# A change to a kernel

A Trainium2 kernel in raw Bass. Each change is traced through the code before it is run; then its result is given, and at the end why.

## The inputs

The reference program's inputs, by name, type and shape:

~~~text
L0_attn_hidden_states: float32 [32, 256, 128]
L0_attn_Wq: float32 [128, 128]
L0_attn_bq: float32 [128]
L0_attn_Wk: float32 [128, 128]
L0_attn_bk: float32 [128]
L0_attn_Wv: float32 [128, 128]
L0_attn_bv: float32 [128]
L0_attn_rel_bias: float32 [32, 16]
L0_ffn_w_up: float32 [512, 128]
L0_ffn_w_down: float32 [128, 512]
L1_attn_w_attn: float32 [128, 384]
L1_attn_b_attn: float32 [384]
L1_attn_w_proj: float32 [128, 128]
L1_attn_b_proj: float32 [128]
L1_ffn_Wr: float32 [128, 8]
L1_ffn_W1: float32 [8, 128, 512]
L1_ffn_b1: float32 [8, 512]
L1_ffn_W2: float32 [8, 512, 128]
L1_ffn_b2: float32 [8, 128]
L2_attn_W_in: float32 [512, 128]
L2_attn_conv_w: float32 [256, 1, 4]
L2_attn_conv_b: float32 [256]
L2_attn_W_x: float32 [96, 256]
L2_attn_W_dt: float32 [256, 64]
L2_attn_b_dt: float32 [256]
L2_attn_log_A: float32 [256, 16]
L2_attn_D_param: float32 [256]
L2_attn_W_out: float32 [128, 256]
L2_attn_ln_w: float32 [128]
L2_attn_ln_b: float32 [128]
L2_ffn_router_weight: float32 [32, 128]
L2_ffn_e_score_bias: float32 [32]
L2_ffn_gate_up_proj: float32 [32, 128, 128]
L2_ffn_down_proj: float32 [32, 128, 64]
L2_ffn_shared_gate_w: float32 [128, 128]
L2_ffn_shared_up_w: float32 [128, 128]
L2_ffn_shared_down_w: float32 [128, 128]
L3_attn_Wz: float32 [128, 128]
L3_attn_bz: float32 [128]
L3_attn_Wh: float32 [128, 128]
L3_attn_bh: float32 [128]
L3_attn_swish_beta: float32 []
L3_attn_ln_gamma: float32 [128]
L3_attn_ln_beta: float32 [128]
L3_ffn_U1: float32 [128, 32]
L3_ffn_V1: float32 [32, 512]
L3_ffn_b1: float32 [512]
L3_ffn_U2: float32 [512, 32]
L3_ffn_V2: float32 [32, 128]
L3_ffn_b2: float32 [128]
~~~

## The kernel

This version passes the check below. Parts that the changes do not touch are left out, as marked.

~~~python
import math
from contextlib import ExitStack
import numpy as np
import concourse.bass as bass
from concourse import mybir
F32 = mybir.dt.float32
BF16 = mybir.dt.bfloat16
HOST_BF16 = mybir.dt.np(BF16)
ALU = mybir.AluOpType
ACT = mybir.ActivationFunctionType
AX = mybir.AxisListType
P = 128
B, S, D = 32, 256, 128
TILES = B * S // P
TB = S // P
H, DH = 16, 8
EPS = 1e-5
def wait(eng, sem, value):
    if not isinstance(value, int) or value > 0:
        eng.wait_ge(sem, value)
def waits(eng, *pairs):
    pairs = [(sem, v if isinstance(v, int) else eng.snap(v)) for sem, v in pairs]
    for sem, v in pairs:
        wait(eng, sem, v)
# ... lines 25 to 28 left out
    def sb(self, name, shape, dt=F32):
        return self.ctx.enter_context(self.nc.sbuf_tensor(f"{self.name}_{name}", shape, dt))
# ... lines 31 to 39 left out
def norm_factors(nc, res, name, then=None):
    st, mean, rstd, rstd2 = res["stats"], res["mean"], res["rstd"], res["rstd2"]
    with ExitStack() as ctx:
        sc = Scope(nc, ctx, name)
# ... lines 44 to 85 left out
def straight(eng, step, n, lead, back=0):
# ... lines 87 to 91 left out
ATT_BUF, ATT_PARTS = 4, 3
def attention_buffers(nc, ctx, a):
    sc = Scope(nc, ctx, "att")
    held = {"Qp": [sc.sb(f"Qp{i}", [P, H, S], BF16) for i in range(ATT_BUF)],
            "Kp": [sc.sb(f"Kp{i}", [P, H, S], BF16) for i in range(ATT_BUF)],
            "V": [sc.sb(f"V{i}", [P, TB, H, 32]) for i in range(ATT_BUF)],
            "wu": sc.sb("wu", [P, 4, P]), "wd": sc.sb("wd", [P, 4, P])}
    shapes = {"wqkv": [P, 3, P], "bqk": [P, 2], "bv": [P, P], "wproj": [P, P], "bproj": [1, P]}
    held["second"] = {n: sc.sb(n, shape) for n, shape in shapes.items()}
    held["second"].update({n: sc.sb(n, [P, P], BF16) for n in ("maskq", "maskk")})
    held["sources"] = {"wqkv": a["L1_qkv"], "bqk": a["L1_bqk"], "bv": a["L1_bv"], "wproj": a["L1_attn_w_proj"],
                       "bproj": a["L1_bproj"], "maskq": a["c_maskq"], "maskk": a["c_maskk"]}
    held["second_loaded"] = sc.sem("second_loaded")
    return held
# ... lines 106 to 112 stand in the diff
    K0Q, K1Q = S, (P if causal else S)
    with ExitStack() as ctx:
        sc = Scope(nc, ctx, name)
        bqs = sc.sb("bqs", [P, 1])
        if causal:
            wqkv, bqk, bv, wproj, bproj, maskq, maskk = (
                held["second"][n] for n in "wqkv bqk bv wproj bproj maskq maskk".split())
        else:
            wqkv, bqk, bv = sc.sb("wqkv", [P, 3, P]), sc.sb("bqk", [P, 2]), sc.sb("bv", [P, P])
        xn = [sc.sb(f"xn{i}", [P, TB, D]) for i in range(2)]
        xnT = sc.sb("xnT", [P, S])
        qk32 = sc.sb("qk32", [P, 2 * S])
# ... lines 125 to 130 stand in the diff
        probs = sc.sb("Pr", [P, NP, 2 * S])
        Pr = [probs[:, i] for i in range(NP)]
        FROM = S - BAND
        osb = [sc.sb(f"osb{i}", [P, S]) for i in range(2)]
        rc = [sc.sb(f"rc{i}", [P, TB, 4]) for i in range(2)]
        prod = [sc.sb(f"prod{i}", [P, TB, 4, DH]) for i in range(2)]
        Sx = [sc.ps(f"Sx{i}", [P, 2 * S]) for i in range(2)]
        SA = [sc.ps(f"SA{i}", [P, 2 * S]) for i in range(2)]
        SB = sc.ps("SB", [P, 2 * S])
# ... lines 140 to 143 left out
        if causal:
# ... lines 145 to 147 left out
            bpart = [sc.sb(f"bpart{i}", [1, P], BF16) for i in range(NPART)]
            bparts, onesb = sc.sb("bparts", [NPART, P], BF16), sc.sb("onesb", [NPART, P], BF16)
        else:
            bmax = sc.sb("bmax", [P, H, BAND], BF16)
            bexp = sc.sb("bexp", [P, NPART, H, BAND], BF16)
            flip = sc.sb("flip", [P, P], BF16)
            band = sc.sb("band", [P, H, BAND])
            tmp, dif, var, nvar = (sc.sb(n, [P, TILES]) for n in ("tmp", "dif", "var", "nvar"))
# ... lines 156 to 162 stand in the diff
        LATE = 4
        BANDS = [range(h, min(h + 3, H)) for h in range(0, H, 3)]
        def slot(b, j):
            return (b + 2, j - LATE) if j >= LATE else (b + 1, j + 8 - LATE)
        SLOTS = 2 * NPART + 2
        packing = [nc.dram_tensor(f"{name}_packing{i}", [SLOTS, DH, H, S], BF16, kind="Internal").ap()
                   for i in range(2)]
        ROWS3 = NPART * DH
        ident, identb = res["ident"], res["identb"]
# ... lines 172 to 174 left out
        else:
# ... lines 176 to 179 left out
            bias = BiasSetup(nc, sc, w, bmax, bexp, BAND, [Sx[0], Sx[1], SA[0]], probs)
        def pair(bank, wd):
            return bank[:, 0:2 * wd].rearrange("p (u q) -> p u q", u=2)
        with nc.Block() as block:
            @block.sync
            def _(sp):
                def part_of_x(i):
                    t = slice(i * FIRST, (i + 1) * FIRST)
                    sp.dma_start(x[:, t], x_rows[:, t]).then_inc(x_in[i], 16)
                def constants(k, sem):
                    sp.wait_ge(s["k_cleared"], k + 1)
                    sp.dma_start(Kp[k][MROW:MROW + 2], w["krows"][0:2]).then_inc(sem, 16)
                    sp.dma_start(Kp[k][CROW:CROW + 6], w["krows"][2:8]).then_inc(sem, 16)
# ... lines 193 to 198 stand in the diff
                else:
# ... lines 200 to 205 stand in the diff
                        sp.dma_start(dst[:], w[n]).then_inc(s["tern_loaded"], 16)
                def step(b, k, a, x_, m, c, p):
                    if a:
                        kb = (k + 3) % BUF
                        dram = packing[kb % 2]
                        if not causal and b <= 0:
                            sp.wait_ge(s["cleared"], kb + 1)
                            sp.wait_ge(s["k_cleared"], kb + 1)
                        if causal and b == -1:
                            sp.wait_ge(s["bsplit"], 5)
                            for i in range(NPART):
                                sp.dma_start(bparts[i:i + 1], bpart[i][:]).then_inc(s["bplaced"], 16)
                        wait(sp, s["split_done"], b + 4)
                        sp.dma_start(dram[0:2 * NPART].rearrange("n e h q -> (e h) n q"),
                                     parts[:].rearrange("p c i q -> p (c i) q")).then_inc(s["written"], 16)
                        sp.dma_start(dram[2 * NPART:SLOTS].rearrange("n e h q -> (e h) n q"),
                                     parts[:, 1, 0:2, :]).then_inc(s["written"], 16)
# ... lines 223 to 228 stand in the diff
                                .then_inc(s["packed"], 16)
                            sp.dma_start(Kp[kb][r], dram[NPART + j:2 * NPART + j].rearrange("n e h q -> (n e) h q"))\
# ... lines 231 to 236 stand in the diff
                        constants(2, s["late_consts"])
                        constants(3, s["late_consts"])
                    if not causal and b == 4:
                        for n, t in held["second"].items():
                            sp.dma_start(t[:], held["sources"][n]).then_inc(held["second_loaded"], 16)
                run_steps(sp, step)
            @block.gpsimd
            def _(g):
                def clear():
                    for k in range(BUF):
# ... lines 247 to 251 left out
                        nc.gpsimd.memset(V[k][:, :, :, DH:DH + 1], 1.0).then_inc(s["ones"], 1)
# ... lines 253 to 273 left out
                def step(b, k, a, x_, m, c, p):
# ... lines 275 to 278 left out
                    bb = b + 3
                    wait(g, s["written"], 32 * bb)
                    wait(g, s["first_part"], bb + 1)
                    q2, r2 = (t[:].rearrange("p (c q) -> p c q", c=2) for t in (qk32, rest))
                    for out in (r2, parts[:, :, 1, :]):
# ... lines 284 to 289 stand in the diff
                run_steps(g, step)
            @block.scalar
            def _(act):
                if not causal:
                    bias.load(act)
                    act.dma_start(ident[:], res["ident_in"]).then_inc(s["idents"], 16)
                    act.dma_start(identb[:], res["identb_in"]).then_inc(s["idents"], 16)
# ... lines 297 to 313 left out
                def project(bb):
                    wait(act, s["xn_used"], bb + 1)
                    wait(act, s["v_mm"], bb)
                    nc.scalar.activation(xnT[:], TURN[:, 0:S], ACT.Copy).then_inc(s["xt_ready"], 1)
                def split(bb):
                    wait(act, s["qk_mm"], bb + 1)
                    wait(act, s["split_done"], bb)
                    wait(act, s["written"], 32 * bb)
# ... lines 322 to 325 left out
                    wait(act, s["qk_ev"], 2 * bb + 2)
                    nc.scalar.activation(parts[:, :, 0, :], qk32[:].rearrange("p (c q) -> p c q", c=2), ACT.Copy)\
                        .then_inc(s["first_part"], 1)
                def evac(b, c):
                    wait(act, s["pv_done"], 16 * b + 4 * c + 4)
                    wait(act, s["ot_mm"], 4 * b + c - 1)
                    nc.scalar.activation(osb[c % 2][:], O[c % 2][:, 0:S], ACT.Copy).then_inc(s["o_ev"], 1)
                def step(b, k, a, x_, m, c, p):
                    for j in range(8):
                        if c:
                            at = 2 * j % NP
                            wait(act, s["pv_done"], 16 * b + 2 * j + 2 - NP)
                            wait(act, s["sa_mm"] if causal else s["biased"], 8 * b + j + 1)
                            nc.scalar.activation(probs[:, at:at + 2, 0:K0Q], pair(SA[j % 2], K0Q), ACT.Exp)\
                                .then_inc(s["ea_done"], 1)
                            wait(act, s["sb_mm"], 8 * b + j + 1)
                            nc.scalar.activation(probs[:, at:at + 2, K0Q:K0Q + K1Q], pair(SB, K1Q), ACT.Exp)\
                                .then_inc(s["eb_done"], 1)
                        if m and j == LATE + 1:
                            kb = (k + 1) % BUF
                            wait(act, s["mt_mm"], b + 2)
                            wait(act, s["mpacked"], 16 * (b + 1))
                            nc.scalar.activation(mrow[kb % 2][:], mps[0:2 * H, :], ACT.Copy).then_inc(s["mrow_ready"], 1)
                            wait(act, s["mrow_ready"], b + 2)
                            act.dma_start(Qp[kb][MROW:MROW + 2, :, :], mrow[kb % 2][:, :]).then_inc(s["mpacked"], 16)
# ... lines 351 to 370 left out
            def _(v):
# ... lines 372 to 401 left out
                def split_bproj():
# ... lines 403 to 405 left out
                    nc.vector.tensor_tensor(brest[:], bproj[:], bpart[0][:], ALU.subtract).then_inc(s["bsplit"], 1)
                    v.wait_ge(s["bsplit"], 3)
# ... lines 408 to 413 stand in the diff
                if not causal:
                    nc.vector.memset(res["ones"][:], 1.0)
# ... lines 416 to 419 left out
                def finish(b, k, c):
# ... lines 421 to 424 left out
                    nc.vector.reciprocal(rc[q][:], o4[:, :, :, DH]).then_inc(s["cseq"], 1)
                    wait(v, s["cseq"], n + 1)
                    for t in range(TB):
                        dst = y[k % 2][:, t, 32 * c:32 * c + 32].rearrange("p (h e) -> p h e", h=4) if causal \
# ... lines 429 to 437 left out
                def add_band(b, j):
                    v.wait_ge(s["sa_mm"], 8 * b + j + 1)
                    near = pair(SA[j % 2], K0Q)[:, :, 0:BAND]
                    nc.vector.tensor_tensor(near, near, band[:, 2 * j:2 * j + 2], ALU.add).then_inc(s["biased"], 1)
                def split_maxima(bb, kb):
                    wait(v, s["red_done"], 16 * bb + 16)
                    wait(v, s["mt_mm"], bb - 1)
                    mp = mparts[kb]
                    nc.vector.tensor_scalar(mp[:, :, 0], Mx[kb][:], -1.0, None, ALU.mult).then_inc(s["mseq"], 1)
                    wait(v, s["mseq"], bb + 1)
                    nc.vector.scalar_tensor_tensor(out=mp[:, :, 1], in0=Mx[kb][:], scalar=-1.0, in1=mp[:, :, 0],
                                                   op0=ALU.mult, op1=ALU.subtract).then_inc(s["mp_ready"], 1)
                def step(b, k, a, x_, m, c, p):
                    if a:
                        bb = b + 3
                        wait(v, s["xn_used"], bb - 1)
# ... lines 454 to 458 left out
                    if not causal and b == -3:
                        bias.split(v)
                        v.wait_ge(s["ones"], BUF)
# ... lines 462 to 470 left out
                    for j in range(8):
                        bb, jj = slot(b, j)
                        if not causal and b == -1 and j == LATE:
                            for g, hs in enumerate(BANDS):
                                v.wait_ge(s["band_mm"], g + 1)
                                nc.vector.tensor_copy(band[:, hs[0]:hs[-1] + 1].rearrange("p h q -> p (h q)"),
                                                      SA[g % 2][:, 0:len(hs) * BAND]).then_inc(s["band_ev"], 1)
                            v.wait_ge(s["band_ev"], len(BANDS))
                        if c and not causal:
                            if j == 0:
                                add_band(b, 0)
# ... lines 482 to 493 stand in the diff
                        if c and j % 2 == 1 and j > 1:
                            finish(b, k, (j - 3) // 2)
                        if p and j == 1:
                            finish(b - 1, k + 3, 3)
                            if not causal:
                                wait(v, s["fin"], 4 * b)
                                for t in range(TB):
                                    nc.vector.bn_stats(stats[:, TB * (b - 1) + t, :], x[:, TB * (b - 1) + t, :])
                        if a and j == 5:
                            bb = b + 3
                            wait(v, s["v_mm"], bb + 1)
                            wait(v, s["pv_done"], 16 * (bb - 3))
                            for t in range(TB):
                                nc.vector.tensor_tensor(
                                    V[(k + 3) % BUF][:, t, :, 0:DH],
                                    TURN[:, t * P:t * P + P].rearrange("p (h e) -> p h e", h=H),
                                    bv[:].rearrange("p (h e) -> p h e", h=H), ALU.add).then_inc(s["v_ready"], 1)
                        if causal and p and j == 7:
                            wait(v, s["pr_mm"], b)
                            xs = x[:, bass.ds(TB * (b - 1), TB), :]
                            nc.vector.tensor_tensor(xs, xs, TURN[:, 0:S].rearrange("p (t d) -> p t d", t=TB), ALU.add)\
                                .then_inc(s["pr_done"], 1)
                            wait(v, s["pr_done"], b + 1)
                            for t in range(TB):
                                nc.vector.bn_stats(stats[:, TB * (b - 1) + t, :], x[:, TB * (b - 1) + t, :])
                run_steps(v, step)
            @block.tensor
            def _(pe):
                if not causal:
# ... lines 523 to 545 stand in the diff
                    Q, K, h0 = Qp[k], Kp[k], 2 * j
                    both = pair(SA[j % 2], K0Q)
                    wait(pe, s["ea_done"], 8 * b + j - 1)
                    for u in range(2):
                        last = nc.tensor.matmul(both[:, u], K[:, h0 + u, 0:P], Q[:, h0 + u, :],
                                                start=(u == 0), stop=(u == 1 and not causal))
                    if causal:
                        last = nc.tensor.matmul(both[:, :, 0:P], identb[:],
                                                maskk[:].unsqueeze(1).to_broadcast([P, 2, P]), start=False, stop=True)
                    last.then_inc(s["sa_mm"], 1)
                def scores_far(b, k, j):
                    Q, K, h0 = Qp[k], Kp[k], 2 * j
                    both = pair(SB, K1Q)
                    wait(pe, s["eb_done"], 8 * b + j)
# ... lines 560 to 569 left out
                    last.then_inc(s["sb_mm"], 1)
                def values(b, k, c):
                    wait(pe, s["o_ev"], 4 * b + c - 1)
                    wait(pe, s["cseq"], 3 * (4 * b + c - 1))
                    wait(pe, s["ea_done"], 8 * b + 2 * c + 2)
                    wait(pe, s["eb_done"], 8 * b + 2 * c + 2)
# ... lines 576 to 579 left out
                    for i in range(4):
                        h, r = 4 * c + i, 32 * i
                        nc.tensor.matmul(O[c % 2][r:r + 32, S - K1Q:S], V[k][:, 1, h, :],
                                         Pr[h % NP][:, K0Q:K0Q + K1Q], start=False, stop=True)\
                            .then_inc(s["pv_done"], 1)
# ... lines 585 to 589 left out
                uses = {"T": (3, "xt_ready", 1), "K": (3, "qk_ev", 2), "Y": (-1, "yt_ev", 1),
                        "M": (1, "mrow_ready", 1), "V": (3, "v_ready", 2), "R": (-1, "pr_done", 1)}
                order = [u for u in uses if causal or u not in "YR"]
                def claim(use, b):
                    at = order.index(use)
                    for n, u in enumerate(order):
                        off, sem, times = uses[u]
                        done = b + off + (1 if n < at else 0)
# ... lines 598 to 606 stand in the diff
                        if c:
                            if j == 0:
                                scores_near(b, k, 0)
# ... lines 610 to 612 left out
                        if m and j == LATE + 1:
                            wait(pe, s["mp_ready"], b + 2)
# ... lines 615 to 619 left out
                            last.then_inc(s["mt_mm"], 1)
# ... lines 621 to 626 left out
                        if causal and p and j == 7:
                            wait(pe, s["yt_ev"], b)
                            wait(pe, s["bplaced"], NPART * 16)
                            claim("R", b)
                            for t in range(TB):
                                nc.tensor.matmul(TURN[:, t * P:t * P + P], yT[:, t * P:t * P + P], wproj[:],
                                                 start=True, stop=False)
                                last = nc.tensor.matmul(TURN[:, t * P:t * P + P], onesb[:], bparts[:],
# ... lines 635 to 642 stand in the diff
                        if not causal and b == -2 and j == 0:
                            pe.wait_ge(s["abs_done"], 2)
                            nc.tensor.matmul(SA[1][:, 0:2], res["ones"][:], total[:], start=True, stop=True)\
                                .then_inc(s["shares_mm"], 1)
                        if not causal and b == -1 and j == LATE:
                            pe.wait_ge(s["thr_ready"], 2)
                            pe.wait_ge(bias.band_placed, NPART * 16)
                            for g, hs in enumerate(BANDS):
                                wait(pe, s["band_ev"], g - 1)
                                for i in range(NPART):
                                    last = nc.tensor.matmul(
                                        SA[g % 2][:, 0:len(hs) * BAND].rearrange("p (h q) -> p h q", q=BAND),
                                        flip[:], bexp[:, i, hs[0]:hs[-1] + 1, :],
# ... lines 656 to 664 stand in the diff
                                last = nc.tensor.matmul(TURN[:, t * P:t * P + P], xnT[:, t * P:t * P + P],
                                                        wqkv[:, 2, :], start=True, stop=True)
                            last.then_inc(s["v_mm"], 1)
                        if c and j % 2 == 0 and j:
                            values(b, k, j // 2 - 1)
                        if p and j == 0:
                            values(b - 1, (k + 3) % BUF, 3)
                        if a and j == 0:
                            wait(pe, s["xn_ready"], 2 * bb + 2)
# ... lines 674 to 677 left out
                        if a and j == 1:
                            wait(pe, s["xt_ready"], bb + 1)
# ... lines 680 to 689 left out
def run_steps(eng, step):
    for b in range(-3, B + 1):
        step(b, b % 4, b + 3 < B, 0 <= b + 2 < B, 0 <= b + 1 < B, 0 <= b < B, b >= 1)
class BiasSetup:
    def __init__(self, nc, sc, w, bmax, bexp, BAND, banks, scratch):
        self.nc, self.w, self.bmax, self.bexp, self.BAND = nc, w, bmax, bexp, BAND
        self.NPART, self.N = NPART, N = 3, 512
        self.rel = sc.sb("rel", [32, H])
# ... lines 698 to 704 stand in the diff
        (self.loaded, self.made, self.got, self.seq, self.stored, self.placed, self.band_placed, self.crows_stored) = (
            sc.sem("bias_" + n) for n in "loaded made got seq stored placed band_placed crows_stored".split())
        self.LP = [bank[0:H, :] for bank in banks]
    def load(self, eng):
        eng.dma_start(self.rel[:], self.w["rel"]).then_inc(self.loaded, 16)
        eng.dma_start(self.hot, self.w["hot"]).then_inc(self.loaded, 16)
    def store(self, sp):
        NPART, N, lparts = self.NPART, self.N, self.lparts
        sp.wait_ge(self.seq, 5)
        sp.dma_start(self.lines.rearrange("i h n -> h i n"), lparts[:]).then_inc(self.stored, 16)
        for i in range(NPART):
            sp.dma_start(self.crows_by_part[:, i].rearrange("c h q -> h c q"),
                         lparts[:, i, 2 * N:3 * N].rearrange("h (c q) -> h c q", c=2)).then_inc(self.crows_stored, 16)
    def place(self, eng):
        N = self.N
# ... lines 720 to 725 stand in the diff
    def look_up(self, pe):
        pe.wait_ge(self.loaded, 32)
        for i in range(3):
            self.nc.tensor.matmul(self.LP[i], self.rel[:], self.hot[:, i, :], start=True, stop=True)\
                .then_inc(self.made, 1)
    def copy_lines(self, act):
        N, line = self.N, self.line
# ... lines 733 to 735 left out
    def split(self, v):
        N, line, lrest, lparts, seq = self.N, self.line, self.lrest, self.lparts, self.seq
        vector = self.nc.vector
        v.wait_ge(self.got, 3)
        vector.tensor_copy(lparts[:, 0], line[:]).then_inc(seq, 1)
        v.wait_ge(seq, 1)
        vector.tensor_tensor(lrest[:], line[:], lparts[:, 0], ALU.subtract).then_inc(seq, 1)
        v.wait_ge(seq, 2)
        vector.tensor_copy(lparts[:, 1], lrest[:]).then_inc(seq, 1)
        v.wait_ge(seq, 3)
        vector.tensor_tensor(line[:], lrest[:], lparts[:, 1], ALU.subtract).then_inc(seq, 1)
        v.wait_ge(seq, 4)
        vector.tensor_copy(lparts[:, 2], line[:]).then_inc(seq, 1)
# ... lines 749 to 751 left out
def attention_constants():
    bf = HOST_BF16
    n = 512
    hot = np.zeros((32, 3, n), np.float32)
    for c in range(2 * S - 1):
        hot[bucket(c - (S - 1)), 0, c] += 1.0
        hot[bucket((S - 1) - c), 1, c] += 1.0
    hot[31, 0:2, 0:2 * S - 1] -= 1.0
    hot[31, 2, 0:S] = 1.0
    hot[0, 2, S:S + P] = 1.0
    hot[31, 2, S + P:2 * S] = 1.0
    krows = np.zeros((8, H, S), bf)
# ... lines 764 to 772 stand in the diff
    for t in range(G):
        nc.vector.tensor_scalar(out[:, t], res["x"][:, G * g + t], res["mean"][:, bass.ds(G * g + t, 1)],
                                rstd[:, bass.ds(G * g + t, 1)], ALU.subtract, ALU.mult).then_inc(inc, 1)
# ... lines 776 to 778 left out
def ternary_ffn(nc, res, name):
# ... lines 780 to 782 left out
    with ExitStack() as ctx:
        sc = Scope(nc, ctx, name)
        wu, wd = res["held"]["wu"], res["held"]["wd"]
# ... lines 786 to 792 left out
        T = sc.ps("T", [P, GT])
# ... lines 794 to 842 left out
        def _(act):
            def step(g, k, on):
                if on(2):
                    wait(act, xn_used, g + 3)
                    wait(act, up_mm, C * (g + 1))
                    nc.scalar.activation(xnT[k][:], T[:], ACT.Copy).then_inc(xt_ready, 1)
# ... lines 849 to 888 left out
    sc = res["scope"]
    tiles = {n: sc.sb(f"{name}_{n}", *(shape if isinstance(shape, tuple) else (shape,))) for n, shape in shapes.items()}
    loaded = sc.sem(f"{name}_loaded")
    def load(sp, only=None):
# ... lines 893 to 895 left out
    res[name] = (tiles, loaded, 16 * len(tiles))
# ... lines 897 to 912 left out
def lowrank_ffn(nc, res, name, out):
    x, ident = res["x"], res["ident"]
    C, R = 4, 32
    held, loaded, LOADS = res["low"]
    u1, v1, u2, v2, b1, b2 = (held[n] for n in ("u1", "v1", "u2", "v2", "b1", "b2"))
    norm_factors(nc, res, name + "n")
    with ExitStack() as ctx:
        sc = Scope(nc, ctx, name)
# ... lines 921 to 924 left out
        T, PP, QQ = (sc.ps(n, [P, GT]) for n in ("T", "PP", "QQ"))
# ... lines 926 to 931 left out
        def _(sp):
            rows = out.rearrange("b (t p) d -> p (b t) d", p=P)
            for g in range(GROUPS):
                sp.wait_ge(added, g + 1)
                sp.dma_start(rows[:, G * g:G * g + G], x[:, G * g:G * g + G]).then_inc(stored, 16)
# ... lines 937 to 965 left out
        def _(act):
            act.wait_ge(loaded, LOADS)
            def step(g, k, on):
                if on(2):
                    wait(act, xn_used, g + 3)
                    wait(act, p_mm, g + 2)
                    nc.scalar.activation(xnT[:], T[:], ACT.Copy).then_inc(xt_ready, 1)
                if on(1):
                    wait(act, up_mm, g + 2)
                    wait(act, q_mm, g)
                    for c in range(C):
                        nc.scalar.activation(hT[(k + 1) % 2][:, c], U[c][:], ACT.Gelu_apprx_tanh,
                                             bias=b1[:, c:c + 1]).then_inc(gelu, 1)
# ... lines 979 to 1013 left out
def expert_choice(nc, res, name, w, load_next):
    x, ident = res["x"], res["ident"]
    E, C = 8, 4
    N = TILES * P
    K = 2 * N // E
    ROW = D + E
    A = K // P
# ... lines 1021 to 1027 left out
    with ExitStack() as outer:
# ... lines 1029 to 1032 left out
        iota, slot = so.sb("iota", [TILES, K]), so.sb("slot", [P, A])
        crow, span = so.sb("crow", [TILES, E, P + 3], BF16), so.sb("span", [TILES, E, 2])
        big, copied = so.sem("big"), so.sem("copied")
        same, prior, tcol = so.sb("same", [P, P]), so.sb("prior", [P, P]), so.sb("tcol", [TILES, 1])
        small = so.sem("small")
        def loads(sp):
            for dst, src in ((same, "same"), (prior, "before"), (tcol, "tcol")):
                sp.dma_start(dst[:], w[src]).then_inc(small, 16)
        def late_loads(sp):
            sp.dma_start(sum_v, x[:]).then_inc(copied, 16)
            for dst, src in ((w1, "w1"), (w2, "w2"), (b1, "b1"), (b2, "b2"), (iota, "iota"), (slot, "slot")):
                sp.dma_start(dst[:], w[src]).then_inc(big, 16)
        router_scores(nc, res, so, name, w, wts, E, loads, late_loads, rows_v)
        choose(nc, res, name, wts, E, K, crow, span, rows_v, (same, prior, tcol, small))
        with ExitStack() as ctx:
# ... lines 1048 to 1054 left out
            hot = [sc.sb(f"hot{i}", [TILES, GT], BF16) for i in range(2)]
            skip, cnt, at = sc.sb("skip", [P, G]), sc.sb("cnt", [P, G]), sc.sb("at", [P, G])
# ... lines 1057 to 1061 left out
            T = sc.ps("T", [P, GT])
# ... lines 1063 to 1070 left out
            res["back"] = [(lo, hi, res["scope"].sem(f"back{lo}")) for lo, hi in ((0, G), (G, 16), (16, 32), (32, 48), (48, TILES))]
# ... lines 1072 to 1074 left out
            def _(sp):
# ... lines 1076 to 1081 left out
                for lo, hi, back in res["back"]:
                    sp.dma_start(x[:, lo:hi], sum_v[:, lo:hi]).then_inc(back, 16)
# ... lines 1084 to 1169 left out
            def _(act):
# ... lines 1171 to 1174 left out
                def gelus(n):
                    e = n // QUARTERS
                    wait(act, down_mm, n - 1)
                    for c in range(C):
                        act.wait_ge(up_mm, n * C + c + 1)
                        nc.scalar.activation(hT[n % 2][:, c], U[c % 2][:], ACT.Gelu,
                                             bias=b1[:, e, c:c + 1]).then_inc(gelu, 1)
# ... lines 1182 to 1187 left out
            def _(pe):
# ... lines 1189 to 1203 left out
                def up(n):
# ... lines 1205 to 1210 left out
                def down(n):
# ... lines 1212 to 1240 left out
def router_scores(nc, res, so, name, w, wts, E, loads, late_loads, keep):
    x, ident = res["x"], res["ident"]
    with ExitStack() as ctx:
        sc = Scope(nc, ctx, name + "r")
# ... lines 1245 to 1250 left out
        T = [sc.ps(f"T{i}", [P, GT]) for i in range(2)]
# ... lines 1252 to 1320 left out
        sc = Scope(nc, ctx, name + "c")
        same, before, tcol, loaded = held
# ... lines 1323 to 1331 left out
        tiles = TILES // BL
# ... lines 1333 to 1419 left out
def choose_constants():
    r = np.arange(P)
    same = (r[:, None] % 8 == r[None, :] % 8)
    before = same & (r[:, None] < r[None, :])
    k = np.arange(2 * TILES * P // 8, dtype=np.float32)
    return {"iota": np.tile(k, (TILES, 1)), "slot": k.reshape(-1, P).T, "tcol": k[:TILES].reshape(TILES, 1),
            "same": same.astype(np.float32), "before": before.astype(np.float32)}
def routed_and_recurrence(nc, res, name, load_next):
    x, ident = res["x"], res["ident"]
    E, PAIRS, TOP = 32, 16, 6
    NQ = PAIRS + 1
    norm_factors(nc, res, name + "n")
    with ExitStack() as ctx:
        sc = Scope(nc, ctx, name)
        held, loaded, LOADS = res["routed"]
        wr, bias, fresh, wg, wu, wd = (held[n] for n in "wr bias fresh wg wu wd".split())
# ... lines 1436 to 1455 left out
        X = sc.ps("X", [P, GT])
# ... lines 1457 to 1459 left out
        crows = nc.dram_tensor(name + "_crows", [2, E, GT], F32, kind="Internal").ap()
# ... lines 1461 to 1615 left out
                    nc.vector.tensor_tensor(sg[k][:], sg[k][:], UB[k][:], ALU.mult).then_inc(s["mseq"], 1)
# ... lines 1617 to 1709 left out
        def _(pe):
# ... lines 1711 to 1730 left out
            def up(g, j, q):
# ... lines 1732 to 1788 left out
def state_space(nc, res, name, load_next):
    x, ident = res["x"], res["ident"]
    NB, N, CH = GT // S, 16, 2
    with ExitStack() as ctx:
        sc = Scope(nc, ctx, name)
        held, loaded, LOADS = res["state"]
        win, wk, wdl, wbc, wdt, wout = (held[n] for n in "win cw wdl wbc wdt wout".split())
        cbias, bdt, dpar, lnw, lnb, la, sel = (held[n] for n in "cbias bdt dpar lnw lnb la sel".split())
        A = sc.sb("A", [P, CH, N])
# ... lines 1798 to 1807 left out
        dtl, bf, br = sc.sb("dtl", [P, GT]), sc.sb("bf", [P, GT]), sc.sb("br", [P, GT])
# ... lines 1809 to 1916 left out
        def _(act):
# ... lines 1918 to 1922 left out
            def first():
# ... lines 1924 to 1931 left out
                nc.scalar.activation(xnp[:, :, 3:PADW], M[:].rearrange("p (b s) -> p b s", b=NB), ACT.Identity,
                                     bias=lnb[:], scale=lnw[:]).then_inc(s["m_read"], 1)
# ... lines 1934 to 1961 left out
            def front(g, k, n):
                b, j = g + 1, (k + 1) % 2
                if n == 0:
# ... lines 1965 to 1967 left out
                    for t in range(G):
                        at = b * G + t
                        nc.scalar.activation(xn[:, t], x[:, at], ACT.Identity, bias=shift[:, at:at + 1],
                                             scale=res["rstd2"][:, at:at + 1]).then_inc(s["xn_ready"], 1)
                if n == 1:
                    wait(act, s["f_mm"], U * b + 1)
                    nc.scalar.activation(xnp[:, :, 3:PADW], M[:].rearrange("p (b s) -> p b s", b=NB), ACT.Identity,
                                         bias=lnb[:], scale=lnw[:]).then_inc(s["m_read"], 1)
                if n in (3, 5):
# ... lines 1977 to 1979 left out
                    nc.scalar.activation(u[j][:, c], M[:], ACT.Identity, bias=cbias[:, c:c + 1]).then_inc(s["m_read"], 1)
# ... lines 1981 to 1992 left out
                if n in (9, 10):
# ... lines 1994 to 1996 left out
                    nc.scalar.activation(et[:, c], M[:], ACT.Exp, bias=bdt[:, c:c + 1]).then_inc(s["m_read"], 1)
                if n == 12:
                    wait(act, s["capped"], b + 1)
                    nc.scalar.activation(et[:], et[:], ACT.Ln, bias=1.0).then_inc(s["ln_done"], 1)
                    wait(act, s["ln_done"], b + 1)
                    wait(act, s["scanned"], N * (b - 1))
                    nc.scalar.activation(dtA[j][:], et[:], ACT.Identity, bias=least[:]).then_inc(s["dt_done"], 1)
# ... lines 2004 to 2014 left out
            def grow_rows(g):
                for t in range(G):
                    at = g * G + t
                    nc.scalar.activation(x[:, at], x[:, at], ACT.Identity, bias=lower[:, at:at + 1],
                                         scale=grow[:, at:at + 1]).then_inc(s["grown"], 1)
# ... lines 2020 to 2044 left out
        def _(v):
# ... lines 2046 to 2095 left out
            def first():
# ... lines 2097 to 2146 left out
        def _(pe):
            pe.wait_ge(loaded, LOADS)
            def first():
# ... lines 2150 to 2253 left out
def program(nc, a, out):
    with ExitStack() as ctx:
        sc = Scope(nc, ctx, "g")
        res = {"x": sc.sb("x", [P, TILES, D]), "stats": sc.sb("stats", [P, TILES, 6]),
               "mean": sc.sb("mean", [P, TILES]), "rstd": sc.sb("rstd", [P, TILES]), "rstd2": sc.sb("rstd2", [P, TILES]),
               "ident": sc.sb("ident", [P, P]), "identb": sc.sb("identb", [P, P], BF16),
               "ones": sc.sb("ones", [P, P]),
               "ident_in": a["c_ident"], "identb_in": a["c_identb"], "out": out}
        res["scope"] = sc
        with ExitStack() as first:
            res["held"] = attention_buffers(nc, first, a)
            for stage in (l0_attn, l0_ffn, l1_attn):
                stage(nc, res, a)
        for stage in (l1_ffn, l2_attn, l2_ffn_l3_attn, l3_ffn):
            stage(nc, res, a)
# ... lines 2269 to 2275 stand in the diff
def l0_ffn(nc, res, a):
    ternary_ffn(nc, res, "f1")
def l3_ffn(nc, res, a):
# ... lines 2279 to 2302 left out
def layout(i):
    def dh(w):
        return w.reshape(w.shape[0], H, DH).transpose(0, 2, 1).reshape(w.shape[0], D)
    def rows(v, n=P):
# ... lines 2307 to 2357 left out
    down = i["L2_ffn_down_proj"].reshape(16, 2, D, 64).transpose(1, 3, 0, 2).reshape(P, 16, D)
# ... lines 2359 to 2375 left out
~~~

## The check

Each version is built for the chip and then run in the instruction-level simulator with its race detector on. The run must end, and the outputs must be finite and agree with the reference within bounds. A version can fail by a data race, a semaphore race, a deadlock, NaN or inf, wrong values, a read of memory that it has not written, or a refusal by the build. The simulator fills memory that was never written with NaN and refuses most reads of bytes that still belong to an earlier tile.

## Change 1, to the kernel above

~~~diff
--- before.py
+++ after.py
@@ -106,7 +106,7 @@
 def attention(nc, res, name, w, causal, held):
     x, mean, rstd, stats = res["x"], res["mean"], res["rstd"], res["stats"]
     scale = 1.0 / math.sqrt(DH)
-    CROW, MROW, KM = 3 * 3 * DH, 96, 96
+    CROW, MROW = 3 * 3 * DH, 96
     NPART, BUF, NP = ATT_PARTS, ATT_BUF, 8
     BAND = 160
     FIRST = 8
@@ -125,6 +125,7 @@
         rest = sc.sb("rest", [P, 2 * S])
         parts = sc.sb("parts", [P, 2, NPART, S], BF16)
         Qp, Kp, V = held["Qp"], held["Kp"], held["V"]
+        Qm, Km = ([sc.sb(f"{n}{i}", [P, 4, S], BF16) for i in range(2)] for n in ("Qm", "Km"))
         Mx = [sc.sb(f"Mx{i}", [P, TB, H]) for i in range(2)]
         mparts = [sc.sb(f"mparts{i}", [P, TB, P // H, H], BF16) for i in range(2)]
         mrow = [sc.sb(f"mrow{i}", [2 * H, S], BF16) for i in range(2)]
@@ -156,7 +157,7 @@
             share, total, thr = sc.sb("share", [P, 512]), sc.sb("total", [P, 2]), sc.sb("thr", [P, 2, 2])
             above, below = sc.sb("above", [P, 2, 512]), sc.sb("below", [P, 2, 512])
         SEMS = ("w v_zero cleared k_cleared ones consts late_consts xn_ready xn_used xt_ready qk_mm qk_ev first_part v_mm v_ready seq split_done written packed "
-                "mx_mm red_done mseq mp_ready mt_mm mrow_ready mpacked sa_mm sb_mm ea_done eb_done pv_done "
+                "m_cleared m_consts m_rows mpk mx_mm red_done mseq mp_ready mt_mm mrow_ready mpacked sa_mm sb_mm ea_done eb_done pv_done "
                 "o_ev ot_mm cseq fin rseq yt_mm yt_ev pr_mm pr_done band_mm band_ev biased bsplit bplaced "
                 "idents norm_step var_ready root_ready tern_loaded abs_done shares_mm thr_ready tern").split()
         s = {n: sc.sem(n) for n in SEMS}
@@ -193,6 +194,10 @@
                     sp.wait_ge(s["cleared"], k + 1)
                     sp.wait_ge(bias.crows_stored, NPART * 16)
                     sp.dma_start(Qp[k][CROW:CROW + 6], bias.crows).then_inc(sem, 16)
+                def rows_of_maxima(k):
+                    sp.wait_ge(bias.crows_stored, NPART * 16)
+                    for r in range(4):
+                        sp.dma_start(Qm[k][32 * r + 24:32 * r + 30], bias.crows[:, 4 * r:4 * r + 4]).then_inc(s["m_rows"], 16)
                 if causal:
                     for k in range(BUF):
                         sp.dma_start(Qp[k][CROW:CROW + 6], w["zrows"]).then_inc(s["consts"], 16)
@@ -200,6 +205,8 @@
                     part_of_x(0)
                     for dst, src in loads:
                         sp.dma_start(dst, src).then_inc(s["w"], 16)
+                    for k in range(2):
+                        sp.dma_start(Km[k][:], w["kmrows"]).then_inc(s["m_consts"], 16)
                     for i in range(1, TILES // FIRST):
                         part_of_x(i)
                     for dst, n in zip(weights, ("up", "down")):
@@ -223,6 +230,19 @@
                         wait(sp, s["written"], 32 * (b + 4))
                         if m:
                             wait(sp, s["mpacked"], 16 * (b + 2))
+                        if b == -3:
+                            sp.wait_ge(s["m_cleared"], 4 if causal else 2)
+                            if not causal:
+                                sp.wait_ge(s["m_consts"], 32)
+                        wait(sp, s["mx_mm"], 16 * (b + 2))
+                        mb = (b + 3) % 2
+                        for r in range(4):
+                            hs = slice(4 * r, 4 * r + 4)
+                            for dst, at, lo, hi in ((Qm, 0, 0, 2), (Qm, 16, 0, 1), (Km, 0, NPART, NPART + 1),
+                                                    (Km, 8, NPART, NPART + 2)):
+                                to = 32 * r + at
+                                sp.dma_start(dst[mb][to:to + DH * (hi - lo)],
+                                             dram[lo:hi, :, hs].rearrange("n e h q -> (n e) h q")).then_inc(s["mpk"], 16)
                         for j in range(3):
                             r = slice(j * ROWS3, (j + 1) * ROWS3)
                             sp.dma_start(Qp[kb][r], dram[0:NPART].rearrange("n e h q -> (n e) h q"))\
@@ -231,6 +251,8 @@
                                 .then_inc(s["packed"], 16)
                     if not causal and b == -3:
                         bias.store(sp)
+                        rows_of_maxima(0)
+                        rows_of_maxima(1)
                         constants(0, s["consts"])
                         constants(1, s["consts"])
                     if not causal and b == -2:
@@ -284,6 +306,7 @@
                         nc.gpsimd.tensor_tensor(out, q2, parts[:, :, 0, :], ALU.subtract).then_inc(s["seq"], 1)
                     wait(g, s["seq"], 2 * bb + 2)
                     wait(g, s["packed"], 6 * 16 * bb)
+                    wait(g, s["mpk"], 16 * 16 * bb)
                     wait(g, s["pv_done"], 16 * b)
                     nc.gpsimd.tensor_tensor(parts[:, :, 2, :], r2, parts[:, :, 1, :], ALU.subtract)\
                         .then_inc(s["split_done"], 1)
@@ -408,6 +431,8 @@
                     nc.vector.tensor_copy(bpart[1][:], brest[:]).then_inc(s["bsplit"], 1)
                     v.wait_ge(s["bsplit"], 4)
                     nc.vector.tensor_tensor(bpart[2][:], brest[:], bpart[1][:], ALU.subtract).then_inc(s["bsplit"], 1)
+                for tile in (*Qm, *Km) if causal else Qm:
+                    nc.vector.memset(tile[:].rearrange("p h q -> p (h q)").bitcast(F32), 0.0).then_inc(s["m_cleared"], 1)
                 for i in range(2):
                     nc.vector.memset(mparts[i][:], 0.0)
                 nc.vector.memset(Mx[0][:, 0, 0:1], 0.0).then_inc(s["pr_done"], 1)
@@ -482,12 +507,13 @@
                             if j < 7:
                                 add_band(b, j + 1)
                         if (x_ if j >= LATE else m):
-                            for t in range(TB):
-                                wait(v, s["mx_mm"], 16 * bb + (2 * jj + t + 1))
-                                wd = P * (t + 1) if causal else S
+                            q, t = divmod(jj, 2)
+                            wd = P * (t + 1) if causal else S
+                            for e in range(2):
+                                wait(v, s["mx_mm"], 16 * bb + (2 * jj + e + 1))
                                 nc.vector.tensor_reduce(
-                                    Mx[(k + 2 - (j < LATE)) % 2][:, t, 2 * jj:2 * jj + 2],
-                                    Sx[t][:, 0:2 * wd].rearrange("p (h q) -> p h q", h=2), AX.X, ALU.max
+                                    Mx[(k + 2 - (j < LATE)) % 2][:, t, 8 * (q // 2) + 4 * e + 2 * (q % 2):8 * (q // 2) + 4 * e + 2 * (q % 2) + 2],
+                                    Sx[e][:, 0:2 * wd].rearrange("p (h q) -> p h q", h=2), AX.X, ALU.max
                                 ).then_inc(s["red_done"], 1)
                         if m and j == LATE - 1:
                             split_maxima(b + 1, (k + 1) % 2)
@@ -523,23 +549,25 @@
                     bias.look_up(pe)
                     pe.wait_ge(s["idents"], 32)
                 pe.wait_ge(w_in, W_ALL)
-                def maxima(b, kb, j):
-                    for t in range(TB):
-                        n = 16 * b + 2 * j + t
-                        wait(pe, s["red_done"], n - 1)
-                        wd = P * (t + 1) if causal else S
-                        both = Sx[t][:, 0:2 * wd].rearrange("p (u q) -> p u q", u=2)
-                        for u in range(2):
-                            h = 2 * j + u
-                            nc.tensor.matmul(both[:, u], Qp[kb][0:KM, h, t * P:t * P + P], Kp[kb][0:KM, h, 0:wd],
-                                             start=(u == 0), stop=False)
+                def maxima(b, j):
+                    q, t = divmod(j, 2)
+                    wd = P * (t + 1) if causal else S
+                    wait(pe, s["red_done"], 16 * b + 2 * j)
+                    both = [Sx[e][:, 0:2 * wd].rearrange("p (u q) -> p u q", u=2) for e in range(2)]
+                    for u in range(2):
+                        for e in range(2):
+                            rows = slice(32 * (2 * (q // 2) + e), 32 * (2 * (q // 2) + e) + 32)
+                            nc.tensor.matmul(both[e][:, u], Qm[b % 2][rows, 2 * (q % 2) + u, t * P:t * P + P],
+                                             Km[b % 2][rows, 2 * (q % 2) + u, 0:wd], start=(u == 0), stop=False)
+                    for e in range(2):
+                        first = 8 * (q // 2) + 4 * e + 2 * (q % 2)
                         if causal:
-                            last = nc.tensor.matmul(both[:, :, wd - P:wd], identb[:],
+                            last = nc.tensor.matmul(both[e][:, :, wd - P:wd], identb[:],
                                                     maskq[:].unsqueeze(1).to_broadcast([P, 2, P]), start=False, stop=True)
                         else:
                             lo, hi = (0, P) if t == 0 else (FROM, S)
-                            last = nc.tensor.matmul(both[:, :, lo:hi], flip[:],
-                                                    bmax[:, 2 * j:2 * j + 2, P * (1 - t) + lo - FROM:P * (1 - t) + hi - FROM],
+                            last = nc.tensor.matmul(both[e][:, :, lo:hi], flip[:],
+                                                    bmax[:, first:first + 2, P * (1 - t) + lo - FROM:P * (1 - t) + hi - FROM],
                                                     start=False, stop=True)
                         last.then_inc(s["mx_mm"], 1)
                 def scores_near(b, k, j):
@@ -598,9 +626,12 @@
                         wait(pe, s[sem], times * max(0, min(done, B)) + (1 if u == "R" else 0))
                 def step(b, k, a, x_, m, c, p):
                     bb = b + 3
+                    if b == 0:
+                        pe.wait_ge(s["consts"], (BUF if causal else 6) * 16)
                     if not causal and b == 0:
                         pe.wait_ge(s["band_ev"], len(BANDS))
                     if c:
+                        wait(pe, s["packed"], 6 * 16 * (b + 1))
                         wait(pe, s["mpacked"], 16 * (b + 1))
                         wait(pe, s["v_ready"], 2 * (b + 1))
                     for j in range(8):
@@ -635,8 +666,10 @@
                                                         start=False, stop=True)
                             last.then_inc(s["pr_mm"], 1)
                         if b == -2 and j == LATE:
-                            pe.wait_ge(s["consts"], (BUF if causal else 6) * 16)
-                            if not causal:
+                            if causal:
+                                pe.wait_ge(s["m_cleared"], 4)
+                            else:
+                                pe.wait_ge(s["m_rows"], 8 * 16)
                                 pe.wait_ge(bias.placed, 16)
                         if not causal and b == 0 and j == LATE:
                             pe.wait_ge(s["late_consts"], 6 * 16)
@@ -656,9 +689,9 @@
                                         start=(i == 0), stop=(i == NPART - 1))
                                 last.then_inc(s["band_mm"], 1)
                         if x_ and j == LATE:
-                            wait(pe, s["packed"], 6 * 16 * (b + 3))
+                            wait(pe, s["mpk"], 16 * 16 * (b + 3))
                         if (x_ if j >= LATE else m):
-                            maxima(slot(b, j)[0], (k + 2 - (j < LATE)) % BUF, slot(b, j)[1])
+                            maxima(*slot(b, j))
                         if a and j == 5:
                             claim("V", b)
                             for t in range(TB):
@@ -698,7 +731,7 @@
         self.hot = scratch[0:32, 3:6]
         self.line = scratch[0:H, 0:3].rearrange("p i n -> p (i n)")
         self.lrest = scratch[0:H, 3:6].rearrange("p i n -> p (i n)")
-        self.lparts = sc.sb("lparts", [H, NPART, 3 * N], BF16)
+        self.lparts = bexp[0:H].rearrange("p i h q -> p (i h q)")[:, 0:NPART * 3 * N].rearrange("p (i n) -> p i n", i=NPART)
         self.lines = nc.dram_tensor(sc.name + "_lines", [NPART, H, 3 * N], BF16, kind="Internal").ap()
         crows = nc.dram_tensor(sc.name + "_crows", [2, NPART, H, S], BF16, kind="Internal").ap()
         self.crows_by_part, self.crows = crows, crows.rearrange("c i h q -> (c i) h q")
@@ -720,6 +753,7 @@
         eng.wait_ge(self.stored, 16)
         eng.dma_start(self.bmax[:], bass.AP(self.lines.tensor, N + S - self.BAND,
                                             [[1, P], [3 * N, H], [1, self.BAND]])).then_inc(self.placed, 16)
+        eng.wait_ge(self.crows_stored, self.NPART * 16)
         for i in range(self.NPART):
             eng.dma_start(self.bexp[:, i], bass.AP(self.lines.tensor, i * H * 3 * N + S - P,
                                                    [[1, P], [3 * N, H], [1, self.BAND]])).then_inc(self.band_placed, 16)
@@ -764,9 +798,12 @@
     krows[0:2] = 1.0
     krows[2:5, :, 0:P] = 1.0
     krows[5:8, :, P:] = 1.0
+    kmrows = np.zeros((4, 32, 4, S), bf)
+    kmrows[:, 24:27, :, 0:P] = 1.0
+    kmrows[:, 27:30, :, P:] = 1.0
     keep = np.tril(np.ones((P, P), bool))
     maskq = np.where(keep, 0.0, -1e30).astype(bf)
-    return {"hot": hot, "krows": krows, "zrows": np.zeros((6, H, S), bf), "maskq": maskq, "maskk": np.ascontiguousarray(maskq.T),
+    return {"hot": hot, "krows": krows, "kmrows": kmrows.reshape(P, 4, S), "zrows": np.zeros((6, H, S), bf), "maskq": maskq, "maskk": np.ascontiguousarray(maskq.T),
             "ident": np.eye(P, dtype=np.float32), "identb": np.eye(P, dtype=bf),
             "flip": np.ascontiguousarray(np.eye(P, dtype=bf)[::-1])}
 def normed(nc, v, res, out, g, rstd, inc):
@@ -2269,7 +2306,7 @@
 def l0_attn(nc, res, a):
     attention(nc, res, "a0", {"x": a["x"], "wqkv": a["L0_qkv"], "bqk": a["L0_bqk"], "bv": a["L0_bv"],
                               "rel": a["L0_attn_rel_bias"], "hot": a["c_hot"], "flip": a["c_flip"],
-                              "krows": a["c_krows"], "up": a["L0_up"], "down": a["L0_down"]}, False, res["held"])
+                              "krows": a["c_krows"], "kmrows": a["c_kmrows"], "up": a["L0_up"], "down": a["L0_down"]}, False, res["held"])
 def l1_attn(nc, res, a):
     norm_factors(nc, res, "n2")
     attention(nc, res, "a2", {"zrows": a["c_zrows"]}, True, res["held"])
~~~

### Trace

1. Hunks in order.
 - `KM` goes.
 - `Qm`, `Km`: two tiles each, [128,4,256] bf16.
 - Four semaphores: `m_cleared m_consts m_rows mpk`.
 - `rows_of_maxima` writes partitions 32r+24..32r+29 of `Qm`.
 - `kmrows` is loaded into `Km`.
 - sp packs 16 small DMAs per batch, on `mpk`.
 - gpsimd waits on `mpk`.
 - vector clears the tiles.
 - The reductions and `maxima` are reordered: Sx index is now e, not t.
 - PE waits move: `consts` to b == 0, `packed` to each c step, `mpk` to LATE.
 - `lparts` becomes a view of `bexp`, and `place` gains a `crows_stored` wait.
 - `kmrows` joins the constants and the argument dictionary.

2. Do the packed rows pair correctly? `dram` slots 0..2 hold Q parts, 3..5 K parts, 6..7 K parts 0 and 1. In group r, Qm rows 0..15 take slots 0:2 (Q0,Q1) and rows 16..23 slot 0 (Q0). Km rows 0..7 take slot 3 (K0), and rows 8..23 slots 3:5 (K0,K1). The products are Q0K0, Q1K0 and Q0K1. The smaller terms are dropped, but this result only feeds the row maximum, which is subtracted as the softmax shift through `MROW`, so a small error there cancels in normalisation. Each DMA source is [8n,4,256], as is its destination.

3. Head numbering: group r = 2*(q//2)+e holds heads 4r..4r+3, so slot 2*(q%2)+u is head 8*(q//2)+4e+2*(q%2)+u. `first` and the Mx columns use the same expression. For j=0: q=0, t=0, heads 0,1 and 4,5. For j=5: q=2, t=1, heads 8,9 and 12,13. For j=7: q=3, t=1, heads 10,11 and 14,15. Over j=0..7 every (t, head) is written once. The bmax columns for t=0 are 32..160, for t=1 0..160, unchanged.

4. Who fills every Qm/Km row first? Non-causal: Km comes whole from `kmrows` (`m_consts` 32 = two DMAs); Qm is zeroed by vector (`m_cleared` 2). sp waits for both at b == -3 before any packing. `rows_of_maxima` follows on the same sp stream after that wait, and also after `crows_stored` 48. It issues 8 DMAs, which `m_rows` 128 covers on PE before the first maxima. Causal: four memsets, `m_cleared` 4, so rows 24..31 are zero on both sides. Rows 30 and 31 stay zero. No NaN source remains. The memset's flattened [P,1024] bf16 becomes 512 F32 words, an even split.

5. Reuse of Qm[bb%2]. sp step b packs batch b+3 after `mx_mm` 16*(b+2), meaning batches 0..b+1 are done. At b=-3 and -2 nothing is needed. At b=-1 the value 16 means batch 0 is finished, and batch 2 overwrites slot 0. At the last packing, b=28, the value is 480, covering batch 29, while batch 31 takes slot 1. Both closed.

6. Could that wait form a cycle? Batch b+1's last maxima is at PE step b, j=3. sp already waits `mpacked` 16*(b+2) when m holds, which follows `mt_mm` at PE step b, j=5, later than j=3. Step b of PE needs only `mpk` 256*(b+3), batch b+2, packed by sp step b-1. At b=-1 that is 512, batches 0 and 1. No cycle.

7. Counting of `mpk`: 4 groups × 4 DMAs × 16 = 256 per batch. The Trainium skill's DMA page warns that two DMAs in flight on one semaphore can fill each other's count. Can batch 1 increment early? Its DMAs follow `split_done` 2, which gpsimd raises only after `mpk` ≥ 256 and `packed` ≥ 96. Thus only the full total of a batch is ever waited on. The same gate keeps `dram` from being rewritten while batch bb-1 is still being read; the reads of it follow `written` 32*(b+4).

8. Removed ordering. The old PE wait on `packed` before maxima also covered `scores`, and now c steps wait `packed` 96*(b+1): step 0 has 96, step 31 has 3072. `consts` is waited at b == 0, before the first scores; batches 2 and 3 have `late_consts` at b=0, LATE. The act DMA into `Qp[kb][MROW]` formerly inherited `cleared` through `packed`; now `mpk` carries it, as its DMAs are issued after the sp waits on `cleared` kb+1 for b ≤ 0. Later reuse of that row inherits `pv_done` 16*b from the gpsimd wait before `split_done`.

9. Sx[0], Sx[1] also serve the bias lookup. Does a first maxima still follow its copy? `m_rows` follows `crows_stored`, which follows `seq` 5 and `got` 3. Ordered.

10. PSUM. Row groups r differ for e=0 and e=1, but their banks are Sx[0] and Sx[1]. The Trainium skill's PSUM page forbids different row tiles in one bank at once; within one bank the next row group arrives only after full-height identity or flip matmuls and after `red_done` 16b+2j. Start on u=0 clears the bank, u=1 overwrites clear columns, and the mask or bias accumulates. K=32 operands start at 0/32/64/96 on both sides, legal tile positions.

11. Is the `red_done` wait stricter? The old t=1 wait was n-1 = 16b+2j, the same number, and reductions still run two per j. For b=0, j=1, both reductions of j=0 must be complete; vector issues them on `mx_mm` 1 and 2. Vector's `add_band(b, j + 1)` before the reduction is unaffected by the order inside the pair.

12. `lparts` in `bexp`: 3*1536 = 4608 elements of 7680 per partition, 16 partitions. vector writes it, sp reads it after `seq` 5 in `lines` and the three crows DMAs. `place` waits `stored` 16 and now `crows_stored` 48 before overwriting bexp. Both readers are finished then. The caller of `place` is left out; sp issues those stores regardless. PE reads bexp after `band_placed`. No other printed line touches it earlier.

13. Space: 8192 bytes added, 9216 removed in the non-causal scope. The causal scope lacks bexp (15360), band (10240) and bmax (5120), so growth there has room from the printed tiles, although some of its tiles are left out. How `layout` prefixes `kmrows` is left out.

14. The riskiest access is the sp overwrite of Qm and Km two batches later. It is closed by `wait(sp, s["mx_mm"], 16 * (b + 2))`. No fault follows from the printed lines, so the forecast is that the version passes, with residual risk in unseen space and constant plumbing.

Verdict before the run: it passes the check (chance of passing: 85 in 100).

### Result

The version passed the check. It also gave the right result on a Trainium2 chip.

## Why change 1 passed

A near version failed with a data race:

~~~text
PsumBankConflict: PSUM bank conflict (core 0): PE WRITE(a0_Sx0) and the earlier PE WRITE(a0_Sx0) both use PSUM bank 0, partitions 0-31, and nothing orders them: the earlier instruction is PE instruction #15 and engine PE is only synchronized with PE instructions through #14. PSUM collision: two Tensor Engine matmuls from different row tiles (stationary operands at SBUF partitions 0 and 64, tiling mode 32x128) write the same PSUM bank quadrant (partitions 0-127 and 0-127) without ordering. The PE array runs different row tiles of one tiling mode concurrently; on trn2 this is NRT error 1004 (PSUM_COLLISION) at 4 or more fp32 columns per matmul and silently wrong sums at 1-2 columns.
[cut]
~~~

From that version to this one (the hunks that bear on the fault; 2 others are left out):

~~~diff
--- before.py
+++ after.py
@@ -551,13 +551,15 @@
                 pe.wait_ge(w_in, W_ALL)
                 def maxima(b, j):
-                    i, t = divmod(j, 2)
+                    q, t = divmod(j, 2)
                     wd = P * (t + 1) if causal else S
                     wait(pe, s["red_done"], 16 * b + 2 * j)
                     both = [Sx[e][:, 0:2 * wd].rearrange("p (u q) -> p u q", u=2) for e in range(2)]
-                    for r in range(4):
-                        rows = slice(32 * r, 32 * r + 32)
-                        nc.tensor.matmul(both[r % 2][:, r // 2], Qm[b % 2][rows, i, t * P:t * P + P],
-                                         Km[b % 2][rows, i, 0:wd], start=(r < 2), stop=False)
+                    for u in range(2):
+                        for e in range(2):
+                            rows = slice(32 * (2 * (q // 2) + e), 32 * (2 * (q // 2) + e) + 32)
+                            nc.tensor.matmul(both[e][:, u], Qm[b % 2][rows, 2 * (q % 2) + u, t * P:t * P + P],
+                                             Km[b % 2][rows, 2 * (q % 2) + u, 0:wd], start=(u == 0), stop=False)
                     for e in range(2):
+                        first = 8 * (q // 2) + 4 * e + 2 * (q % 2)
                         if causal:
                             last = nc.tensor.matmul(both[e][:, :, wd - P:wd], identb[:],
~~~

The easiest place to break was the four 32-row matmuls in `maxima`, because they write `Sx[0]` and `Sx[1]` from different row groups of the array. The line that keeps it right is `rows = slice(32 * (2 * (q // 2) + e), 32 * (2 * (q // 2) + e) + 32)`. Inside one call the row group depends on `e`, which also picks the bank, so both `u` writes to `Sx[e]` come from the same row tile.

The near version looped `for r in range(4)` with `both[r % 2][:, r // 2]` and rows `32 * r`. So r=0 and r=2 both wrote `Sx[0]`, from partitions 0 and 64, with only the r=1 matmul into `Sx[1]` between them and no wait. The message names this pair: `a0_Sx0`, partitions 0 and 64, tiling mode 32x128, PE synchronized only through #14.

In this version a bank passes from one 32-row group to another only between calls, as at j=3 to j=4 (0 to 64 for `Sx[0]`). There `wait(pe, s["red_done"], 16 * b + 2 * j)` requires the reductions of the previous call, and each follows that bank's `mx_mm`.

The deciding rule is in the Trainium skill's PSUM page and in the message: different row tiles may not write one bank at once, and software must order them.

The trace in hindsight. The forecast was right. Step 10 decided it: it notes that the row groups differ for e=0 and e=1 but land in different banks, and that in one bank "the next row group arrives only after full-height identity or flip matmuls and after `red_done` 16b+2j". Recounted, j=4 of batch 0 waits for 8, the two reductions each of j=0 to 3. It did not spell out that u=0 and u=1 share a group, though step 3's `r = 2*(q//2)+e` gives it.

No step of it fails, but step 11 compares only the old t=1 wait: the old t=0 wait was 16b+2j-1, so the wait before the `Sx[0]` matmuls is now stricter by one. Steps 9, 12 and 13 lean on left-out lines: the copy out of the lookup banks, the caller of `place`, the unseen tiles and `layout`. The pass settles the space and the constant plumbing.

To carry over. When a matmul is split into 32-row groups of one tiling mode that write shared PSUM banks, list the row group and bank of each matmul in issue order, and check that a bank quadrant changes row group only across an explicit drain or a semaphore wait that follows the completion of the earlier group's matmuls.
